# A change to a kernel

A Trainium2 kernel in raw Bass. Each change is traced through the code before it is run; then its result is given, and at the end why.

## The inputs

From the reference program:

~~~python
kernel_name = 'mk_gnn_resnorm_d1_gnn_r32_19520d'
_drawn_inputs = setup_inputs
def setup_inputs(seed: int=0):
    np.random.seed(seed)
    _w = jnp.asarray
    def _rec_inputs():
        import jax
        import jax.numpy as jnp
        _gk = jax.random.key(seed)
        x = -0.0008691 + 1 * jax.random.normal(jax.random.fold_in(_gk, 1), (3125, 64), jnp.float32)
        _s = jax.random.randint(jax.random.fold_in(_gk, 2), (25000,), 0, 3125, jnp.int32)
        _d = jax.random.randint(jax.random.fold_in(_gk, 3), (25000,), 0, 3125, jnp.int32)
        _loop = jnp.arange(3125, dtype=jnp.int32)
        src = jnp.concatenate([_s, _d, _loop])
        dst = jnp.concatenate([_d, _s, _loop])
        _o = jnp.argsort(dst, stable=True)
        src = src[_o]
        dst = dst[_o]
        edge_attr_8 = -0.000153872 + 1.00011 * jax.random.normal(jax.random.fold_in(_gk, 12), (53125, 8), jnp.float32)
        return (x, src, dst, edge_attr_8)
    x, src, dst, edge_attr_8 = _rec_inputs()
    def _L0_gnn_setup():
        import jax, jax.numpy as jnp
        import numpy as np
        N_NODES = 625
        N_EDGES = 31250
        C = 64
        H = 64
        N_BASIS = 8
        key = jax.random.key(seed)
        ks = jax.random.split(key, 10)
        def glorot(k, shape):
            fan_in, fan_out = (shape[0], shape[1])
            lim = np.sqrt(6.0 / (fan_in + fan_out)).astype(np.float32)
            return jax.random.uniform(k, shape, jnp.float32, -lim, lim)
        return {'p': jax.random.normal(ks[0], (N_NODES, C), jnp.float32), 'idx_i': jax.random.randint(ks[1], (N_EDGES,), 0, N_NODES), 'idx_j': jax.random.randint(ks[2], (N_EDGES,), 0, N_NODES), 'basis': jax.random.normal(ks[3], (N_EDGES, N_BASIS), jnp.float32), 'pp_W': glorot(ks[4], (C, C)), 'pp_b': jnp.zeros((C,), jnp.float32), 'pi_W1': glorot(ks[5], (2 * C, H)), 'pi_b1': jnp.zeros((H,), jnp.float32), 'pi_W2': glorot(ks[6], (H, H * N_BASIS)), 'ii_W': glorot(ks[7], (H, C)), 'ii_b': jnp.zeros((C,), jnp.float32)}
    _L0_gnn_all = _L0_gnn_setup()
    _L0_gnn_in = {k: v for k, v in _L0_gnn_all.items() if k in ('pp_W', 'pp_b', 'pi_W1', 'pi_b1', 'pi_W2', 'ii_W', 'ii_b')}
    del _L0_gnn_all
    return {'x': x, 'src': src, 'dst': dst, 'edge_attr_8': edge_attr_8, 'L0_gnn_pp_W': _L0_gnn_in['pp_W'], 'L0_gnn_pp_b': _L0_gnn_in['pp_b'], 'L0_gnn_pi_W1': _L0_gnn_in['pi_W1'], 'L0_gnn_pi_b1': _L0_gnn_in['pi_b1'], 'L0_gnn_pi_W2': _L0_gnn_in['pi_W2'], 'L0_gnn_ii_W': _L0_gnn_in['ii_W'], 'L0_gnn_ii_b': _L0_gnn_in['ii_b']}
def setup_inputs(seed=0):
    import zlib
    import numpy as np
    out = dict(_drawn_inputs(seed))
    spreads = {'L0_gnn_pp_b': (0.0, 0.1), 'L0_gnn_pi_b1': (0.0, 0.1), 'L0_gnn_ii_b': (0.0, 0.1)}
    factors = {}
    for name, (base, spread) in spreads.items():
        noise = np.random.default_rng([zlib.crc32(name.encode()), seed]).standard_normal(out[name].shape)
        drawn = base * np.exp(spread * noise) if base else spread * noise
        out[name] = jnp.asarray(drawn.astype(out[name].dtype))
    for name, factor in factors.items():
        out[name] = (out[name] * factor).astype(out[name].dtype)
    return out
~~~

## The kernel

This version passes the check below. Parts that the changes do not touch are left out, as marked.

~~~python
import concourse.bass as bass
from concourse import mybir
from contextlib import ExitStack
F32 = mybir.dt.float32
F16 = mybir.dt.float16
BF16 = mybir.dt.bfloat16
I32 = mybir.dt.int32
U32 = mybir.dt.uint32
ALU = mybir.AluOpType
ACT = mybir.ActivationFunctionType
AX = mybir.AxisListType
def gnn_residual_norm_kernel(nc, x, src, dst, basis, pp_w, pp_b, pi_w1, pi_b1, pi_w2, ii_w, ii_b, out):
    P = 128
    N, C = x.shape
    E = src.shape[0]
    NB = basis.shape[1]
    H = ii_w.shape[0]
    TG = 4
    DVE_TILE = 1
    TA = TG - 1
    TP = 2 * TG
    EP = P * TP
    PAIRS = -(-E // EP)
    GROUPS = 2 * PAIRS
    TILES = GROUPS * TG
    LAST = E - (PAIRS - 1) * EP
    LFULL, LREST = LAST // TP, LAST % TP
    assert PAIRS >= 4 and LFULL and LREST and C == H == 64
    HALF = (N + 1) // 2 + 1
    REST = N - HALF
    SB_COLS = HALF // 4
    assert HALF % 4 == 0 and SB_COLS <= 512
    BLK = -(-HALF // P)
    FULL = HALF // BLK
    HTAIL = (HALF - FULL * BLK, REST - FULL * BLK)
    USED = FULL + 1
    assert all(0 < n < BLK for n in HTAIL) and 96 <= FULL < P
    TABLE_CHUNKS = ((0, 8), (8, BLK))
    assert max(HTAIL) <= 8 and REST // BLK == FULL
    SPRAY = FULL // 16 * 16
    CHUNKS = [(lo, min(lo + 4, BLK)) for lo in range(0, BLK, 4)]
    b_parts_table = nc.dram_tensor("b_parts_table", (N + P, 2 * H), F16, kind="Internal").ap()
    a_table = nc.dram_tensor("a_table", (N, H), F32, kind="Internal").ap()
    b_table = nc.dram_tensor("b_table", (N + 1, H), F32, kind="Internal").ap()
    beyond_table = nc.dram_tensor("beyond_table", (PAIRS * EP,), F16, kind="Internal").ap()
    ctx = ExitStack()
    with ctx:
        def sb(name, shape, dt=F32):
            return ctx.enter_context(nc.sbuf_tensor(name, shape, dt))
        def sem(name):
            return ctx.enter_context(nc.semaphore(name))
        bank = [ctx.enter_context(nc.psum_tensor(f"bank{i}", [P, 512], F32)) for i in range(8)]
# ... lines 53 to 55 left out
        BASE = 256
        WIN = TG * P // 2
        index = sb("index", [P, 3, TILES], I32)
# ... lines 59 to 61 left out
        basis_sb = sb("basis_sb", [P, TILES, NB])
        x_sb = sb("x_sb", [P, 2, BLK, C])
# ... lines 64 to 68 left out
        iib_row = sb("iib_row", [P, C])
        iiw_sb = sb("iiw_sb", [H, C])
        ident = sb("ident", [P, P])
        node_i = sb("node_i", [P, HALF], I32)
        node_row = sb("node_row", [P, HALF], F16)
# ... lines 74 to 76 left out
        ab_sb = sb("ab_sb", [P, 2, 2, BLK, H])
# ... lines 78 to 82 left out
        src_f = sb("src_f", [P, TILES])
        upper = sb("upper", [P, TILES])
        valid = sb("valid", [P, TILES])
        dst_f = sb("dst_f", [P, TILES])
        base_row = sb("base_row", [1, PAIRS])
        beyond = sb("beyond", [P, TILES], F16)
# ... lines 89 to 92 left out
        flags = sb("flags", [1, GROUPS], I32)
        ones = sb("ones", [P, P])
        b_parts = sb("b_parts", [P, 2, BLK, 2, H], F16)
        place = sb("place", [P, TILES, 3])
# ... lines 97 to 106 left out
        prod = sb("prod", [P, 2, TG, NB + 1, C])
# ... lines 108 to 115 left out
        x_sum = sb("x_sum", [P, 2, BLK])
        xc = sb("xc", [P, 2, BLK, C])
        centre = sb("centre", [P, P])
        mean_of = sb("mean_of", [P, P])
        var = sb("var", [P, 2, BLK])
        std = sb("std", [P, 2, BLK])
        rstd = sb("rstd", [P, 2, BLK])
        eps = sb("eps", [P, 1])
        root_eps = sb("root_eps", [P, 1])
        s_index = sem("s_index")
        s_basis = sem("s_basis")
        s_iib = sem("s_iib")
        s_x = sem("s_x")
# ... lines 129 to 134 left out
        s_iota = sem("s_iota")
# ... lines 136 to 138 left out
        s_xc = sem("s_xc")
        s_p1 = sem("s_p1")
        s_th = sem("s_th")
        s_a_ps = sem("s_a_ps")
        s_b_ps = sem("s_b_ps")
        s_a = sem("s_a")
        s_b = sem("s_b")
        s_w2t = sem("s_w2t")
        s_w2c = sem("s_w2c")
        s_v = sem("s_v")
        s_vc = sem("s_vc")
        s_a_table = sem("s_a_table")
        s_b_table = sem("s_b_table")
        s_b_parts = sem("s_b_parts")
        s_b_parts_table = sem("s_b_parts_table")
        s_zeros = sem("s_zeros")
        s_edge_i = sem("s_edge_i")
        s_base = sem("s_base")
        s_beyond = sem("s_beyond")
        s_beyond_table = sem("s_beyond_table")
        s_outside = sem("s_outside")
        s_flags = sem("s_flags")
        extra = sem("extra")
# ... lines 162 to 165 left out
        windowed = sem("windowed")
# ... lines 167 to 188 left out
        s_centre = sem("s_centre")
# ... lines 190 to 194 left out
        stored = sem("stored")
        block = ctx.enter_context(nc.Block())
        def by_partition(t):
            return [t[h * HALF:h * HALF + FULL * BLK, :].rearrange("(p j) c -> p j c", j=BLK) for h in range(2)]
        def last_nodes(t, h):
            lo = h * HALF + FULL * BLK
            return t[lo:lo + HTAIL[h], :].rearrange("(o j) c -> o j c", o=1)
        first_x = x[0:USED * BLK, :].rearrange("(p j) c -> p j c", j=BLK)
        second_x = by_partition(x)[1]
        def write_table(eng, table, rows_of, h, ready, done):
            for lo, hi in TABLE_CHUNKS:
                eng.wait_ge(ready, (hi + 3) // 4)
                eng.dma_start(by_partition(table)[h][:, lo:hi, :], rows_of[0:FULL, h, lo:hi, :]).then_inc(done, 16)
                if lo == 0:
                    eng.dma_start(last_nodes(table, h), rows_of[FULL:USED, h, 0:HTAIL[h], :]).then_inc(done, 16)
        N_TABLE = 16 * 2 * (len(TABLE_CHUNKS) + 1)
        b_parts_rows = b_parts[:, :, :, :, :].rearrange("p h j a k -> p h j (a k)")
        @block.sync
        def _(sp):
            sp.dma_start(x_sb[0:SPRAY, 0, :, :], first_x[0:SPRAY, :, :]).then_inc(s_x, 16)
            sp.dma_start(x_sb[0:SPRAY, 1, :, :], second_x[0:SPRAY, :, :]).then_inc(s_x, 16)
            sp.dma_start(x_sb[SPRAY:USED, 0, :, :], first_x[SPRAY:USED, :, :]).then_inc(s_x, 16)
            sp.wait_ge(s_pre, 1)
            whole = (PAIRS - 1) * EP
            for i, v in ((2, dst), (0, src)):
                sp.dma_start(index[:, i, 0:TILES - TP].rearrange("p (q t) -> p q t", t=TP),
                             v[0:whole].rearrange("(q p t) -> p q t", p=P, t=TP)).then_inc(s_index, 16)
                sp.dma_start(index[0:LFULL, i, TILES - TP:TILES],
                             v[whole:E - LREST].rearrange("(p t) -> p t", t=TP)).then_inc(s_index, 16)
                sp.dma_start(index[LFULL:LFULL + 1, i, TILES - TP:TILES - TP + LREST],
                             v[E - LREST:E].rearrange("(p t) -> p t", p=1)).then_inc(s_index, 16)
            def load_beyond(i):
                sp.dma_start(win_beyond[:, :], beyond_table[bass.ds(i * EP, EP)].rearrange("(o e) -> o e", o=1).to_broadcast([P, EP])
                             ).then_inc(win_beyond_loaded, 16)
            def load_rows(i):
                first = sp.value_load(index[0:1, 2, bass.ds(TP * i, 1)], min_val=0, max_val=N - 1)
                sp.dma_start(win_rows[:, :, :].rearrange("p a k -> p (a k)"), b_parts_table[bass.ds(first, P), :]
                             ).then_inc(win_rows_loaded, 16)
            sp.wait_ge(s_beyond, 1)
            table = beyond_table.rearrange("(q p t) -> p q t", p=P, t=TP)
            by_pair = beyond[:, :].rearrange("p (q t) -> p q t", t=TP)
            sp.dma_start(table[:, 0:2, :], by_pair[:, 0:2, :]).then_inc(s_beyond_table, 16)
            sp.dma_start(table[:, 2:PAIRS, :], by_pair[:, 2:PAIRS, :]).then_inc(s_beyond_table, 16)
            write_table(sp, a_table, ab_sb[:, 0], 0, s_a, s_a_table)
            sp.wait_ge(s_beyond_table, 32)
            load_beyond(0)
            for h in range(2):
                write_table(sp, b_parts_table, b_parts_rows, h, s_b_parts, s_b_parts_table)
            sp.wait_ge(s_zeros, 1)
            sp.dma_start(b_parts_table[N:N + P, :], zeros[:, 0:2 * H].bitcast(F16)).then_inc(s_b_parts_table, 16)
            sp.dma_start(b_table[N:N + 1, :], zeros[0:1, 0:2 * H].bitcast(F32)).then_inc(s_b_table, 16)
            sp.dma_start(basis_sb[:, 0:TILES - TP, :].rearrange("p (q t) b -> p q (t b)", t=TP),
                         basis[0:whole, :].rearrange("(q p t) b -> p q (t b)", p=P, t=TP)).then_inc(s_basis, 16)
            sp.dma_start(basis_sb[0:LFULL, TILES - TP:TILES, :],
                         basis[whole:E - LREST, :].rearrange("(p t) b -> p t b", t=TP)).then_inc(s_basis, 16)
            sp.dma_start(basis_sb[LFULL:LFULL + 1, TILES - TP:TILES - TP + LREST, :],
                         basis[E - LREST:E, :].rearrange("(p t) b -> p t b", p=1)).then_inc(s_basis, 16)
            sp.wait_ge(s_index, 16 * 6)
            sp.wait_ge(s_b_parts_table, N_TABLE + 16)
            load_rows(0)
            write_table(sp, b_table, ab_sb[:, 1], 0, s_b, s_b_table)
            def load_window(i):
                sp.wait_ge(win_hot_ready, i)
                load_beyond(i)
                sp.wait_ge(windowed, 2 * i)
                load_rows(i)
            with sp.Fori(1, PAIRS) as i:
                load_window(i)
            for q, (lo, hi) in enumerate(CHUNKS):
                sp.wait_ge(normed, q + 1)
                for h, whole in enumerate(by_partition(out)):
                    sp.dma_start(whole[:, lo:hi, :], y[0:FULL, h, lo:hi, :]).then_inc(stored, 16)
                    if lo == 0:
                        sp.dma_start(last_nodes(out, h), y[FULL:USED, h, 0:HTAIL[h], :]).then_inc(stored, 16)
            sp.wait_ge(stored, 16 * (2 * len(CHUNKS) + 2))
        @block.gpsimd
        def _(pool):
            pool.memset(w_diag[:, :, :], 0.0)
            pool.memset(w1_diag[:, :, :, :], 0.0).then_inc(s_wclear, 1)
# ... lines 274 to 281 left out
            def fetch(slot, i, done, **how):
                for t in range(TG):
                    pool.indirect_dma_start(
                        rows[:, slot, t, :], None, (a_table, b_table)[i][:, :],
                        bass.IndirectOffsetOnAxis(stage[:, slot, i, t:t + 1].bitcast(U32), 0), **how
                    ).then_inc(done, 16)
            def gather(g, pair, slot, first):
                pool.wait_ge(staged, g + 1)
                if not first:
                    pool.wait_ge(h_added, g - 1)
                pool.sem_inc(pool_turns, 1)
                fetch(slot, 0, gathered[slot])
                outside_here = pool.value_load(flags[0:1, bass.ds(g, 1)], min_val=0, max_val=P * TG)
                with pool.If(outside_here > 0):
                    pool.wait_ge(gathered[slot], TG * 16 * (pair + 1))
                    pool.sem_inc(pool_turns, 1)
                    fetch(slot, 1, extra, compute_op=ALU.add)
                    pool.reg_add(extra_due, extra_due, TG * 16)
                    pool.wait_ge(extra, extra_due)
                pool.sem_inc(rows_whole, 1)
# ... lines 302 to 316 left out
            pool.reg_mov(extra_due, 0)
            pool.wait_ge(s_flags, 1)
            pool.wait_ge(s_a_table, N_TABLE)
            pool.wait_ge(s_b_table, N_TABLE + 16)
            gather(0, 0, 0, True)
            gather(1, 0, 1, True)
            gather(2, 1, 0, False)
# ... lines 324 to 336 left out
        def _(dve):
            v = nc.vector
            step = [0]
            def chain(inst):
                step[0] += 1
                inst.then_inc(s_dve, 1)
                dve.wait_ge(s_dve, step[0])
            v.memset(index[:, :, TILES - TP:TILES], 0)
            v.memset(basis_sb[:, TILES - TP:TILES, :], 0.0).then_inc(s_pre, 1)
            v.memset(zeros[:, :], 0.0).then_inc(s_zeros, 1)
            v.memset(ones[:, :], 1.0)
            v.memset(eps[:, :], 1e-5)
            v.memset(agg[:, HALF:USED * BLK], 0.0)
            dve.wait_ge(s_x, 16 * 6)
            for lo, hi in CHUNKS:
                v.tensor_copy(x_pairs[0:USED, lo:hi, :, :].rearrange("p j h c -> p h j c"), x_sb[0:USED, :, lo:hi, :]).then_inc(s_pairs, 1)
            dve.wait_ge(s_ident, 2)
            v.tensor_copy(ident16[:, :], ident[:, :])
            dve.wait_ge(s_index, 16 * 6)
            v.tensor_copy(base_row[:, :], index[0:1, 2, 0:TILES:TP]).then_inc(s_base, 1)
            chain(v.tensor_copy(dst_f[:, :], index[:, 2, :]))
            for b, (lo, hi) in enumerate(CHUNKS):
                dve.wait_ge(s_xt, b + 1)
                v.tensor_copy(x_turned[:, lo * USED:hi * USED], bank[b][:, 0:(hi - lo) * USED]).then_inc(s_xc, 1)
            dve.wait_ge(s_edge_i, 2)
            v.tensor_scalar(valid[:, :], edge_i[:, :], float(E), None, ALU.is_lt)
            v.tensor_tensor(beyond[:, :].rearrange("p (q t) -> p q t", t=TP),
                                  dst_f[:, :].rearrange("p (q t) -> p q t", t=TP),
                                  bank[3][:, BASE:BASE + PAIRS].unsqueeze(2).to_broadcast([P, PAIRS, TP]), ALU.subtract
                                  ).then_inc(s_beyond, 1)
# ... lines 367 to 375 left out
                            op=ALU.add).then_inc(s_outside, 1)
            chain(v.tensor_tensor(from_n[:, :], from_n[:, :], inside[:, :], ALU.mult))
            chain(v.tensor_tensor(index[:, 1, :], from_n[:, :], dst_f[:, :], ALU.add))
            def stage_index(g, slot):
                v.tensor_copy(stage[:, slot, :, :], index[:, 0:2, bass.ds(TG * g, TG)]).then_inc(staged, 1)
            stage_index(0, 0)
            stage_index(1, 1)
            def window_one_hot(i, first):
                dve.wait_ge(win_beyond_loaded, 16 * (i + 1))
                if not first:
                    dve.wait_ge(windowed, 2 * i)
                v.tensor_scalar(win_hot[:, :, :].rearrange("n p t -> n (p t)"), win_beyond[:, :], lane[:, 0:1], None,
                                ALU.is_equal).then_inc(win_hot_ready, 1)
            dve.wait_ge(s_w1, 16 * 3)
            for q, (lo, hi) in enumerate(CHUNKS):
                dve.wait_ge(s_a_ps, q + 1)
                v.tensor_tensor(ab_sb[0:USED, 0, :, lo:hi, :],
                                bank[q][0:USED, 0:(hi - lo) * P].rearrange("p (j h c) -> p h j c", h=2, c=H),
                                b1_row[0:USED, :, :].unsqueeze(2).to_broadcast([USED, 2, hi - lo, H]), ALU.add).then_inc(s_a, 1)
            window_one_hot(0, True)
            v.tensor_copy(flags[:, :], bank[3][0:1, BASE:BASE + GROUPS]).then_inc(s_flags, 1)
            for q, (lo, hi) in enumerate(CHUNKS):
                dve.wait_ge(s_b, q + 1)
                v.tensor_tensor(b_parts[0:USED, :, lo:hi, 1, :], ab_sb[0:USED, 1, :, lo:hi, :], b_parts[0:USED, :, lo:hi, 0, :],
                                ALU.subtract).then_inc(s_b_parts, 1)
            dve.wait_ge(s_w2t, 1)
            v.tensor_copy(w2_turned[:, :, :, :],
                          bank[4][0:H, :].rearrange("j (b k) -> j b k", k=H).unsqueeze(2).to_broadcast([H, NB, 2, H])
                          ).then_inc(s_w2c, 1)
            dve.wait_ge(s_v, 1)
            chain(v.tensor_copy(v_f[:, :], bank[5][:, :]))
            chain(v.tensor_copy(v_parts[:, 0, :], v_f[:, :]))
            v.tensor_tensor(v_parts[:, 1, :], v_f[:, :], v_parts[:, 0, :], ALU.subtract).then_inc(s_vc, 1)
            dve.wait_ge(s_iota, 1)
            v.tensor_copy(node_row[:, :], node_i[:, :])
            chain(v.tensor_copy(src_f[:, :], index[:, 0, :]))
            chain(v.tensor_scalar(upper[:, :], src_f[:, :], float(HALF), None, ALU.is_ge))
            v.scalar_tensor_tensor(out=place[:, :, 0], in0=upper[:, :], scalar=-float(HALF), in1=src_f[:, :],
                                   op0=ALU.mult, op1=ALU.add)
            chain(v.tensor_tensor(place[:, :, 2], upper[:, :], valid[:, :], ALU.mult))
            chain(v.tensor_tensor(place[:, :, 1], valid[:, :], place[:, :, 2], ALU.subtract))
            chain(v.memset(mean_of[:, :], 0.0))
            for h in range(2):
                last = v.memset(mean_of[64 * h:64 * h + 64, C * h:C * h + C], 1.0 / C)
            chain(last)
            v.tensor_tensor(centre[:, :], ident[:, :], mean_of[:, :], ALU.subtract).then_inc(s_centre, 1)
            chain(v.tensor_reduce(x_sum[0:USED, :, :], x_sb[0:USED, :, :, :], axis=AX.X, op=ALU.add))
            chain(v.scalar_tensor_tensor(out=xc[0:USED, :, :, :].rearrange("p h j c -> p (h j) c"),
                                         in0=x_sum[0:USED, :, :].rearrange("p h j -> p (h j)").unsqueeze(2).to_broadcast([USED, 2 * BLK, C]),
                                         scalar=-1.0 / C, in1=x_sb[0:USED, :, :, :].rearrange("p h j c -> p (h j) c"),
                                         op0=ALU.mult, op1=ALU.add))
            chain(v.tensor_scalar(xc[0:USED, :, :, :], xc[0:USED, :, :, :], 2.0, None, ALU.mult))
            dve.wait_ge(s_basis, 16 * 3)
            dve.wait_ge(s_iib, 16)
            chain(v.tensor_copy(prod[:, :, :, NB, :].rearrange("p s t c -> p (s t) c"),
                                iib_row[:, :].unsqueeze(1).to_broadcast([P, 2 * TG, C])))
            def take_h(g, pair, slot, stage_next):
                dve.wait_ge(gathered[slot], TG * 16 * (pair + 1))
                dve.wait_ge(rows_whole, g + 1)
                if stage_next:
                    stage_index(g + 2, slot)
                dve.wait_ge(windowed, g + 1)
                v.tensor_tensor(h_sb[:, slot, :, :], rows[:, slot, :, :],
                                turn_ps[slot][:, WIN:WIN + TG * H].rearrange("p (t k) -> p t k", k=H),
                                ALU.add).then_inc(h_added, 1)
                v.tensor_copy(basis_g[:, slot, :, :], basis_sb[:, bass.ds(TG * g, TG), :])
                dve.wait_ge(h_added, g + 1)
                v.tensor_copy(h_parts[:, slot, :, 0, :], h_sb[:, slot, :, :]).then_inc(h_high, 1)
                dve.wait_ge(h_high, g + 1)
                v.tensor_tensor(h_parts[:, slot, :, 1, :], h_sb[:, slot, :, :], h_parts[:, slot, :, 0, :],
                                ALU.subtract).then_inc(h_ready, 1)
            def products(g, slot):
                dve.wait_ge(hv_ready, TG * g + DVE_TILE + 1)
                v.tensor_tensor(prod[:, slot, DVE_TILE, 0:NB, :],
                                hv_ps[DVE_TILE % 2][:, :].rearrange("p (b c) -> p b c", c=C),
                                basis_g[:, slot, DVE_TILE, :].unsqueeze(2).to_broadcast([P, NB, C]),
                                ALU.mult).then_inc(dve_products, 1)
            def sum_products(g, slot):
                dve.wait_ge(act_products, TA * (g + 1))
                dve.wait_ge(dve_products, g + 1)
                v.tensor_reduce(z_sb[:, slot, :, :], prod[:, slot, :, :, :].rearrange("p t b c -> p t c b"),
                                axis=AX.X, op=ALU.add).then_inc(z_ready, 1)
            def one_hots(g, slot, first):
                if not first:
                    dve.wait_ge(parts_ready, g - 1)
                v.tensor_copy(place_g[:, slot, :, :], place[:, bass.ds(TG * g, TG), :]).then_inc(placed, 1)
                dve.wait_ge(placed, g + 1)
                if not first:
                    dve.wait_ge(scattered, TG * (g - 1))
                for t in range(TG):
                    v.tensor_scalar(onehot[:, slot, t, :], node_row[:, :], place_g[:, slot, t, 0:1], None,
                                    ALU.is_equal).then_inc(onehot_ready, 1)
            def group(g, pair, slot, first, more=True):
                take_h(g, pair, slot, more)
                if slot == 1 and more:
                    window_one_hot(pair + 1, False)
                sum_products(g - 1, 1 - slot)
                products(g, slot)
                one_hots(g - 1, 1 - slot, first)
            take_h(0, 0, 0, True)
            products(0, 0)
            for g in (1, 2, 3):
                group(g, g // 2, g % 2, g < 3)
            with dve.Fori(2, PAIRS - 1) as i:
                for slot in range(2):
                    group(2 * i + slot, i, slot, False)
            for g in (GROUPS - 2, GROUPS - 1):
                group(g, PAIRS - 1, g % 2, False, more=False)
            sum_products(GROUPS - 1, 1)
            one_hots(GROUPS - 1, 1, False)
            for b in (0, 2):
                dve.wait_ge(sums_done, b + 1)
                v.tensor_copy(agg[:, b * SB_COLS:(b + 1) * SB_COLS], sums_ps[b][:, 0:SB_COLS]).then_inc(agg_ready, 1)
            for q, (lo, hi) in enumerate(CHUNKS):
# ... lines 490 to 504 left out
        def _(act):
            a = nc.scalar
            act.dma_start(x_sb[SPRAY:FULL, 1, :, :], second_x[SPRAY:FULL, :, :]).then_inc(s_x, 16)
            act.dma_start(x_sb[FULL:USED, 1, 0:HTAIL[1], :], last_nodes(x, 1)).then_inc(s_x, 16)
            act.dma_start(x_sb[FULL:USED, 1, HTAIL[1]:BLK, :], x[0:BLK - HTAIL[1], :].rearrange("(o j) c -> o j c", o=1)).then_inc(s_x, 16)
            act.wait_ge(s_wclear, 1)
            for h in range(2):
                part = slice(64 * h, 64 * h + 64)
                act.dma_start(w_diag[part, h, :], pp_w[:, :]).then_inc(s_w, 16)
# ... lines 514 to 525 left out
            for q, (lo, hi) in enumerate(CHUNKS):
                act.wait_ge(s_b_ps, q + 1)
                b_ps = bank[4 + q][0:USED, 0:(hi - lo) * P].rearrange("p (j h c) -> p h j c", h=2, c=H)
                a.activation(ab_sb[0:USED, 1, :, lo:hi, :], b_ps, ACT.Copy)
                a.activation(b_parts[0:USED, :, lo:hi, 0, :], b_ps, ACT.Copy).then_inc(s_b, 1)
            write_table(act, b_table, ab_sb[:, 1], 1, s_b, s_b_table)
            act.dma_start(iib_row[:, :], ii_b.rearrange("(o c) -> o c", o=1).to_broadcast([P, C])).then_inc(s_iib, 16)
            def copy_h(g, slot):
                act.wait_ge(h_transposed, g + 1)
                a.activation(h_turned[:, slot, :, :], turn_ps[slot][:, 0:TG * P // 2].bitcast(F16).rearrange("p (t e) -> p t e", e=P),
                             ACT.Copy).then_inc(h_copied, 1)
            def products(g, slot, t):
                act.wait_ge(hv_ready, TG * g + t + 1)
                for b in range(NB):
                    last = a.activation(prod[:, slot, t, b, :], hv_ps[t % 2][:, b * C:(b + 1) * C], ACT.Copy,
                                        scale=basis_g[:, slot, t, b:b + 1])
                last.then_inc(act_products, 1)
            def messages(g, slot, first):
                act.wait_ge(z_ready, g + 1)
                if not first:
                    act.wait_ge(parts_ready, g - 1)
                a.activation(msg[:, slot, :, :], z_sb[:, slot, :, :], ACT.Tanh)
                a.activation(split[:, slot, :, 0, :], z_sb[:, slot, :, :], ACT.Tanh).then_inc(activated, 1)
            def group(g, slot, first_messages, back=True):
                copy_h(g, slot)
                for t in range(TG):
                    if t != DVE_TILE:
                        products(g, slot, t)
                    if t == 0 and back:
                        messages(g - 1, 1 - slot, first_messages)
# ... lines 556 to 574 left out
        def _(pe):
            m = nc.tensor
            pe.wait_ge(s_ident, 2)
            for j in range(BLK):
                if j % 4 == 0:
                    pe.wait_ge(s_pairs, j // 4 + 1)
                last = m.transpose(bank[j // 4][:, (j % 4) * USED:(j % 4 + 1) * USED],
                                   x_pairs[0:USED, j, :, :].rearrange("p h c -> p (h c)"), ident[0:USED, 0:USED])
                if j == BLK - 1:
                    pe.wait_ge(s_base, 1)
                    last = m.matmul(bank[3][:, BASE:BASE + PAIRS], ones[0:1, :], base_row[:, :], start=True, stop=True)
                if j % 4 == 3 or j == BLK - 1:
                    last.then_inc(s_xt, 1)
            pe.wait_ge(s_w, 16 * 4)
            for b, (lo, hi) in enumerate(CHUNKS):
                pe.wait_ge(s_xc, b + 1)
                m.matmul(bank[4 + b][:, 0:(hi - lo) * USED], w_diag[:, :, :].rearrange("p h c -> p (h c)"),
                         x_turned[:, lo * USED:hi * USED], start=True, stop=True).then_inc(s_p1, 1)
            pe.wait_ge(s_w1, 16 * 3)
            for i, ready in enumerate((s_a_ps, s_b_ps)):
                for j in range(BLK):
                    pe.wait_ge(s_th, j // 4 + 1 if i == 0 else len(CHUNKS))
# ... lines 597 to 605 left out
            pe.wait_ge(s_w2, 16 * 2)
            pe.wait_ge(s_a, len(CHUNKS))
            pe.wait_ge(s_b, len(CHUNKS))
            pe.wait_ge(s_flags, 1)
            w2_b = w2_sb[:, :].rearrange("k (j b) -> k b j", b=NB)
            for b in range(NB):
                last = m.transpose(bank[4][0:H, b * H:(b + 1) * H], w2_b[:, b, :], ident[0:H, 0:H])
# ... lines 613 to 622 left out
            def transpose_h(g, slot):
                pe.wait_ge(h_ready, g + 1)
                for t in range(TG):
                    last = m.transpose(turn_ps[slot][:, t * P // 2:(t + 1) * P // 2].bitcast(F16),
                                       h_parts[:, slot, t, :, :].rearrange("p a k -> p (a k)"), ident16[:, :])
                last.then_inc(h_transposed, 1)
# ... lines 629 to 654 left out
            def window_rows(g, pair, slot):
                pe.wait_ge(win_hot_ready, pair + 1)
                pe.wait_ge(win_rows_loaded, 16 * (pair + 1))
                for t in range(TG):
                    for part in range(2):
                        last = m.matmul(turn_ps[slot][:, WIN + t * H:WIN + (t + 1) * H], win_hot[:, :, TG * slot + t],
                                        win_rows[:, part, :], start=(part == 0), stop=(part == 1))
                last.then_inc(windowed, 1)
            def group(g, pair, slot, first=False, back=True, more=True):
                transpose_h(g, slot)
                for t in range(TG):
                    if back and t != 1:
                        scatter_tile(g - 2, slot, max(t - 1, 0))
                    times_v(g, slot, t, first)
                    if t == 1 and more:
                        window_rows(g + 1, pair + slot, 1 - slot)
                if back:
                    scatter_tile(g - 2, slot, TG - 1)
# ... lines 673 to 692 left out
_INS = ['x', 'src', 'dst', 'edge_attr_8', 'L0_gnn_pp_W', 'L0_gnn_pp_b', 'L0_gnn_pi_W1', 'L0_gnn_pi_b1',
        'L0_gnn_pi_W2', 'L0_gnn_ii_W', 'L0_gnn_ii_b']
def kernel(**inputs):
# ... lines 696 to 701 left out
    for name in _INS:
        a = _np.ascontiguousarray(inputs[name])
        arrays[f"in_{name}_dram"] = a
        args.append(nc.dram_tensor(f"in_{name}_dram", a.shape, _mybir.dt.from_np(a.dtype), kind="ExternalInput").ap())
    shape = inputs['x'].shape
    args.append(nc.dram_tensor("out_0_dram", tuple(shape), _mybir.dt.float32, kind="ExternalOutput").ap())
# ... lines 708 to 711 left out
~~~

## The check

Each version is built for the chip and then run in the instruction-level simulator with its race detector on. The run must end, and the outputs must be finite and agree with the reference within bounds. A version can fail by a data race, a semaphore race, a deadlock, NaN or inf, wrong values, a read of memory that it has not written, or a refusal by the build. The simulator fills memory that was never written with NaN and refuses most reads of bytes that still belong to an earlier tile.

## Change 1, to the kernel above

~~~diff
--- before.py
+++ after.py
@@ -24,6 +24,7 @@
     GROUPS = 2 * PAIRS
     TILES = GROUPS * TG
     LAST = E - (PAIRS - 1) * EP
+    EARLY = 2
     LFULL, LREST = LAST // TP, LAST % TP
     assert PAIRS >= 4 and LFULL and LREST and C == H == 64
     HALF = (N + 1) // 2 + 1
@@ -122,7 +123,9 @@
         rstd = sb("rstd", [P, 2, BLK])
         eps = sb("eps", [P, 1])
         root_eps = sb("root_eps", [P, 1])
-        s_index = sem("s_index")
+        s_dst = sem("s_dst")
+        s_src = sem("s_src")
+        s_first_basis = sem("s_first_basis")
         s_basis = sem("s_basis")
         s_iib = sem("s_iib")
         s_x = sem("s_x")
@@ -142,6 +145,7 @@
         s_a_ps = sem("s_a_ps")
         s_b_ps = sem("s_b_ps")
         s_a = sem("s_a")
+        s_b_high = sem("s_b_high")
         s_b = sem("s_b")
         s_w2t = sem("s_w2t")
         s_w2c = sem("s_w2c")
@@ -154,7 +158,10 @@
         s_zeros = sem("s_zeros")
         s_edge_i = sem("s_edge_i")
         s_base = sem("s_base")
+        s_base_ps = sem("s_base_ps")
+        s_eps = sem("s_eps")
         s_beyond = sem("s_beyond")
+        s_first_beyond = sem("s_first_beyond")
         s_beyond_table = sem("s_beyond_table")
         s_outside = sem("s_outside")
         s_flags = sem("s_flags")
@@ -216,13 +223,16 @@
             sp.dma_start(x_sb[SPRAY:USED, 0, :, :], first_x[SPRAY:USED, :, :]).then_inc(s_x, 16)
             sp.wait_ge(s_pre, 1)
             whole = (PAIRS - 1) * EP
-            for i, v in ((2, dst), (0, src)):
+            for i, v, done in ((2, dst, s_dst), (0, src, s_src)):
                 sp.dma_start(index[:, i, 0:TILES - TP].rearrange("p (q t) -> p q t", t=TP),
-                             v[0:whole].rearrange("(q p t) -> p q t", p=P, t=TP)).then_inc(s_index, 16)
+                             v[0:whole].rearrange("(q p t) -> p q t", p=P, t=TP)).then_inc(done, 16)
                 sp.dma_start(index[0:LFULL, i, TILES - TP:TILES],
-                             v[whole:E - LREST].rearrange("(p t) -> p t", t=TP)).then_inc(s_index, 16)
+                             v[whole:E - LREST].rearrange("(p t) -> p t", t=TP)).then_inc(done, 16)
                 sp.dma_start(index[LFULL:LFULL + 1, i, TILES - TP:TILES - TP + LREST],
-                             v[E - LREST:E].rearrange("(p t) -> p t", p=1)).then_inc(s_index, 16)
+                             v[E - LREST:E].rearrange("(p t) -> p t", p=1)).then_inc(done, 16)
+            by_pair = basis_sb[:, :, :].rearrange("p (q t) b -> p q (t b)", t=TP)
+            basis_by_pair = basis[0:whole, :].rearrange("(q p t) b -> p q (t b)", p=P, t=TP)
+            sp.dma_start(by_pair[:, 0:EARLY, :], basis_by_pair[:, 0:EARLY, :]).then_inc(s_first_basis, 16)
             def load_beyond(i):
                 sp.dma_start(win_beyond[:, :], beyond_table[bass.ds(i * EP, EP)].rearrange("(o e) -> o e", o=1).to_broadcast([P, EP])
                              ).then_inc(win_beyond_loaded, 16)
@@ -232,24 +242,18 @@
                              ).then_inc(win_rows_loaded, 16)
             sp.wait_ge(s_beyond, 1)
             table = beyond_table.rearrange("(q p t) -> p q t", p=P, t=TP)
-            by_pair = beyond[:, :].rearrange("p (q t) -> p q t", t=TP)
-            sp.dma_start(table[:, 0:2, :], by_pair[:, 0:2, :]).then_inc(s_beyond_table, 16)
-            sp.dma_start(table[:, 2:PAIRS, :], by_pair[:, 2:PAIRS, :]).then_inc(s_beyond_table, 16)
+            beyond_by_pair = beyond[:, :].rearrange("p (q t) -> p q t", t=TP)
+            sp.dma_start(table[:, 0:EARLY, :], beyond_by_pair[:, 0:EARLY, :]).then_inc(s_first_beyond, 16)
+            sp.dma_start(table[:, EARLY:PAIRS, :], beyond_by_pair[:, EARLY:PAIRS, :]).then_inc(s_beyond_table, 16)
             write_table(sp, a_table, ab_sb[:, 0], 0, s_a, s_a_table)
-            sp.wait_ge(s_beyond_table, 32)
+            sp.wait_ge(s_first_beyond, 16)
             load_beyond(0)
             for h in range(2):
                 write_table(sp, b_parts_table, b_parts_rows, h, s_b_parts, s_b_parts_table)
             sp.wait_ge(s_zeros, 1)
             sp.dma_start(b_parts_table[N:N + P, :], zeros[:, 0:2 * H].bitcast(F16)).then_inc(s_b_parts_table, 16)
             sp.dma_start(b_table[N:N + 1, :], zeros[0:1, 0:2 * H].bitcast(F32)).then_inc(s_b_table, 16)
-            sp.dma_start(basis_sb[:, 0:TILES - TP, :].rearrange("p (q t) b -> p q (t b)", t=TP),
-                         basis[0:whole, :].rearrange("(q p t) b -> p q (t b)", p=P, t=TP)).then_inc(s_basis, 16)
-            sp.dma_start(basis_sb[0:LFULL, TILES - TP:TILES, :],
-                         basis[whole:E - LREST, :].rearrange("(p t) b -> p t b", t=TP)).then_inc(s_basis, 16)
-            sp.dma_start(basis_sb[LFULL:LFULL + 1, TILES - TP:TILES - TP + LREST, :],
-                         basis[E - LREST:E, :].rearrange("(p t) b -> p t b", p=1)).then_inc(s_basis, 16)
-            sp.wait_ge(s_index, 16 * 6)
+            sp.wait_ge(s_dst, 16 * 3)
             sp.wait_ge(s_b_parts_table, N_TABLE + 16)
             load_rows(0)
             write_table(sp, b_table, ab_sb[:, 1], 0, s_b, s_b_table)
@@ -258,12 +262,23 @@
                 load_beyond(i)
                 sp.wait_ge(windowed, 2 * i)
                 load_rows(i)
-            with sp.Fori(1, PAIRS) as i:
+            cuts = [EARLY + (PAIRS - 1 - EARLY) * n // 3 for n in range(4)]
+            for n, (lo, hi) in enumerate(zip(cuts, cuts[1:])):
+                if n:
+                    sp.wait_ge(windowed, n)
+                sp.dma_start(by_pair[:, lo:hi, :], basis_by_pair[:, lo:hi, :]).then_inc(s_basis, 16)
+            sp.dma_start(basis_sb[0:LFULL, TILES - TP:TILES, :],
+                         basis[whole:E - LREST, :].rearrange("(p t) b -> p t b", t=TP)).then_inc(s_basis, 16)
+            sp.dma_start(basis_sb[LFULL:LFULL + 1, TILES - TP:TILES - TP + LREST, :],
+                         basis[E - LREST:E, :].rearrange("(p t) b -> p t b", p=1)).then_inc(s_basis, 16)
+            load_window(1)
+            sp.wait_ge(s_beyond_table, 16)
+            with sp.Fori(2, PAIRS) as i:
                 load_window(i)
             for q, (lo, hi) in enumerate(CHUNKS):
                 sp.wait_ge(normed, q + 1)
-                for h, whole in enumerate(by_partition(out)):
-                    sp.dma_start(whole[:, lo:hi, :], y[0:FULL, h, lo:hi, :]).then_inc(stored, 16)
+                for h, rows_out in enumerate(by_partition(out)):
+                    sp.dma_start(rows_out[:, lo:hi, :], y[0:FULL, h, lo:hi, :]).then_inc(stored, 16)
                     if lo == 0:
                         sp.dma_start(last_nodes(out, h), y[FULL:USED, h, 0:HTAIL[h], :]).then_inc(stored, 16)
             sp.wait_ge(stored, 16 * (2 * len(CHUNKS) + 2))
@@ -294,6 +309,7 @@
                 outside_here = pool.value_load(flags[0:1, bass.ds(g, 1)], min_val=0, max_val=P * TG)
                 with pool.If(outside_here > 0):
                     pool.wait_ge(gathered[slot], TG * 16 * (pair + 1))
+                    pool.wait_ge(s_b_table, N_TABLE + 16)
                     pool.sem_inc(pool_turns, 1)
                     fetch(slot, 1, extra, compute_op=ALU.add)
                     pool.reg_add(extra_due, extra_due, TG * 16)
@@ -317,7 +333,6 @@
             pool.reg_mov(extra_due, 0)
             pool.wait_ge(s_flags, 1)
             pool.wait_ge(s_a_table, N_TABLE)
-            pool.wait_ge(s_b_table, N_TABLE + 16)
             gather(0, 0, 0, True)
             gather(1, 0, 1, True)
             gather(2, 1, 0, False)
@@ -341,25 +356,26 @@
                 step[0] += 1
                 inst.then_inc(s_dve, 1)
                 dve.wait_ge(s_dve, step[0])
+            v.memset(eps[:, :], 1e-5).then_inc(s_eps, 1)
             v.memset(index[:, :, TILES - TP:TILES], 0)
             v.memset(basis_sb[:, TILES - TP:TILES, :], 0.0).then_inc(s_pre, 1)
             v.memset(zeros[:, :], 0.0).then_inc(s_zeros, 1)
             v.memset(ones[:, :], 1.0)
-            v.memset(eps[:, :], 1e-5)
             v.memset(agg[:, HALF:USED * BLK], 0.0)
             dve.wait_ge(s_x, 16 * 6)
             for lo, hi in CHUNKS:
                 v.tensor_copy(x_pairs[0:USED, lo:hi, :, :].rearrange("p j h c -> p h j c"), x_sb[0:USED, :, lo:hi, :]).then_inc(s_pairs, 1)
             dve.wait_ge(s_ident, 2)
             v.tensor_copy(ident16[:, :], ident[:, :])
-            dve.wait_ge(s_index, 16 * 6)
-            v.tensor_copy(base_row[:, :], index[0:1, 2, 0:TILES:TP]).then_inc(s_base, 1)
-            chain(v.tensor_copy(dst_f[:, :], index[:, 2, :]))
             for b, (lo, hi) in enumerate(CHUNKS):
                 dve.wait_ge(s_xt, b + 1)
                 v.tensor_copy(x_turned[:, lo * USED:hi * USED], bank[b][:, 0:(hi - lo) * USED]).then_inc(s_xc, 1)
+            dve.wait_ge(s_dst, 16 * 3)
+            v.tensor_copy(base_row[:, :], index[0:1, 2, 0:TILES:TP]).then_inc(s_base, 1)
+            chain(v.tensor_copy(dst_f[:, :], index[:, 2, :]))
             dve.wait_ge(s_edge_i, 2)
             v.tensor_scalar(valid[:, :], edge_i[:, :], float(E), None, ALU.is_lt)
+            dve.wait_ge(s_base_ps, 1)
             v.tensor_tensor(beyond[:, :].rearrange("p (q t) -> p q t", t=TP),
                                   dst_f[:, :].rearrange("p (q t) -> p q t", t=TP),
                                   bank[3][:, BASE:BASE + PAIRS].unsqueeze(2).to_broadcast([P, PAIRS, TP]), ALU.subtract
@@ -376,6 +392,7 @@
                             op=ALU.add).then_inc(s_outside, 1)
             chain(v.tensor_tensor(from_n[:, :], from_n[:, :], inside[:, :], ALU.mult))
             chain(v.tensor_tensor(index[:, 1, :], from_n[:, :], dst_f[:, :], ALU.add))
+            dve.wait_ge(s_src, 16 * 3)
             def stage_index(g, slot):
                 v.tensor_copy(stage[:, slot, :, :], index[:, 0:2, bass.ds(TG * g, TG)]).then_inc(staged, 1)
             stage_index(0, 0)
@@ -392,12 +409,13 @@
                 v.tensor_tensor(ab_sb[0:USED, 0, :, lo:hi, :],
                                 bank[q][0:USED, 0:(hi - lo) * P].rearrange("p (j h c) -> p h j c", h=2, c=H),
                                 b1_row[0:USED, :, :].unsqueeze(2).to_broadcast([USED, 2, hi - lo, H]), ALU.add).then_inc(s_a, 1)
+            v.tensor_copy(flags[:, :], bank[3][0:1, BASE:BASE + GROUPS]).then_inc(s_flags, 1)
+            for q, (lo, hi) in enumerate(CHUNKS):
+                dve.wait_ge(s_b_high, q + 1)
+                v.tensor_tensor(b_parts[0:USED, :, lo:hi, 1, :],
+                                bank[4 + q][0:USED, 0:(hi - lo) * P].rearrange("p (j h c) -> p h j c", h=2, c=H),
+                                b_parts[0:USED, :, lo:hi, 0, :], ALU.subtract).then_inc(s_b_parts, 1)
             window_one_hot(0, True)
-            v.tensor_copy(flags[:, :], bank[3][0:1, BASE:BASE + GROUPS]).then_inc(s_flags, 1)
-            for q, (lo, hi) in enumerate(CHUNKS):
-                dve.wait_ge(s_b, q + 1)
-                v.tensor_tensor(b_parts[0:USED, :, lo:hi, 1, :], ab_sb[0:USED, 1, :, lo:hi, :], b_parts[0:USED, :, lo:hi, 0, :],
-                                ALU.subtract).then_inc(s_b_parts, 1)
             dve.wait_ge(s_w2t, 1)
             v.tensor_copy(w2_turned[:, :, :, :],
                           bank[4][0:H, :].rearrange("j (b k) -> j b k", k=H).unsqueeze(2).to_broadcast([H, NB, 2, H])
@@ -406,29 +424,6 @@
             chain(v.tensor_copy(v_f[:, :], bank[5][:, :]))
             chain(v.tensor_copy(v_parts[:, 0, :], v_f[:, :]))
             v.tensor_tensor(v_parts[:, 1, :], v_f[:, :], v_parts[:, 0, :], ALU.subtract).then_inc(s_vc, 1)
-            dve.wait_ge(s_iota, 1)
-            v.tensor_copy(node_row[:, :], node_i[:, :])
-            chain(v.tensor_copy(src_f[:, :], index[:, 0, :]))
-            chain(v.tensor_scalar(upper[:, :], src_f[:, :], float(HALF), None, ALU.is_ge))
-            v.scalar_tensor_tensor(out=place[:, :, 0], in0=upper[:, :], scalar=-float(HALF), in1=src_f[:, :],
-                                   op0=ALU.mult, op1=ALU.add)
-            chain(v.tensor_tensor(place[:, :, 2], upper[:, :], valid[:, :], ALU.mult))
-            chain(v.tensor_tensor(place[:, :, 1], valid[:, :], place[:, :, 2], ALU.subtract))
-            chain(v.memset(mean_of[:, :], 0.0))
-            for h in range(2):
-                last = v.memset(mean_of[64 * h:64 * h + 64, C * h:C * h + C], 1.0 / C)
-            chain(last)
-            v.tensor_tensor(centre[:, :], ident[:, :], mean_of[:, :], ALU.subtract).then_inc(s_centre, 1)
-            chain(v.tensor_reduce(x_sum[0:USED, :, :], x_sb[0:USED, :, :, :], axis=AX.X, op=ALU.add))
-            chain(v.scalar_tensor_tensor(out=xc[0:USED, :, :, :].rearrange("p h j c -> p (h j) c"),
-                                         in0=x_sum[0:USED, :, :].rearrange("p h j -> p (h j)").unsqueeze(2).to_broadcast([USED, 2 * BLK, C]),
-                                         scalar=-1.0 / C, in1=x_sb[0:USED, :, :, :].rearrange("p h j c -> p (h j) c"),
-                                         op0=ALU.mult, op1=ALU.add))
-            chain(v.tensor_scalar(xc[0:USED, :, :, :], xc[0:USED, :, :, :], 2.0, None, ALU.mult))
-            dve.wait_ge(s_basis, 16 * 3)
-            dve.wait_ge(s_iib, 16)
-            chain(v.tensor_copy(prod[:, :, :, NB, :].rearrange("p s t c -> p (s t) c"),
-                                iib_row[:, :].unsqueeze(1).to_broadcast([P, 2 * TG, C])))
             def take_h(g, pair, slot, stage_next):
                 dve.wait_ge(gathered[slot], TG * 16 * (pair + 1))
                 dve.wait_ge(rows_whole, g + 1)
@@ -472,10 +467,23 @@
                 sum_products(g - 1, 1 - slot)
                 products(g, slot)
                 one_hots(g - 1, 1 - slot, first)
+            dve.wait_ge(s_first_basis, 16)
             take_h(0, 0, 0, True)
+            dve.wait_ge(s_iota, 1)
+            v.tensor_copy(node_row[:, :], node_i[:, :])
+            chain(v.tensor_copy(src_f[:, :], index[:, 0, :]))
+            chain(v.tensor_scalar(upper[:, :], src_f[:, :], float(HALF), None, ALU.is_ge))
+            v.scalar_tensor_tensor(out=place[:, :, 0], in0=upper[:, :], scalar=-float(HALF), in1=src_f[:, :],
+                                   op0=ALU.mult, op1=ALU.add)
+            chain(v.tensor_tensor(place[:, :, 2], upper[:, :], valid[:, :], ALU.mult))
+            chain(v.tensor_tensor(place[:, :, 1], valid[:, :], place[:, :, 2], ALU.subtract))
+            dve.wait_ge(s_iib, 16)
+            chain(v.tensor_copy(prod[:, :, :, NB, :].rearrange("p s t c -> p (s t) c"),
+                                iib_row[:, :].unsqueeze(1).to_broadcast([P, 2 * TG, C])))
             products(0, 0)
             for g in (1, 2, 3):
                 group(g, g // 2, g % 2, g < 3)
+            dve.wait_ge(s_basis, 16 * 5)
             with dve.Fori(2, PAIRS - 1) as i:
                 for slot in range(2):
                     group(2 * i + slot, i, slot, False)
@@ -483,6 +491,17 @@
                 group(g, PAIRS - 1, g % 2, False, more=False)
             sum_products(GROUPS - 1, 1)
             one_hots(GROUPS - 1, 1, False)
+            chain(v.memset(mean_of[:, :], 0.0))
+            for h in range(2):
+                last = v.memset(mean_of[64 * h:64 * h + 64, C * h:C * h + C], 1.0 / C)
+            chain(last)
+            v.tensor_tensor(centre[:, :], ident[:, :], mean_of[:, :], ALU.subtract).then_inc(s_centre, 1)
+            chain(v.tensor_reduce(x_sum[0:USED, :, :], x_sb[0:USED, :, :, :], axis=AX.X, op=ALU.add))
+            chain(v.scalar_tensor_tensor(out=xc[0:USED, :, :, :].rearrange("p h j c -> p (h j) c"),
+                                         in0=x_sum[0:USED, :, :].rearrange("p h j -> p (h j)").unsqueeze(2).to_broadcast([USED, 2 * BLK, C]),
+                                         scalar=-1.0 / C, in1=x_sb[0:USED, :, :, :].rearrange("p h j c -> p (h j) c"),
+                                         op0=ALU.mult, op1=ALU.add))
+            chain(v.tensor_scalar(xc[0:USED, :, :, :], xc[0:USED, :, :, :], 2.0, None, ALU.mult))
             for b in (0, 2):
                 dve.wait_ge(sums_done, b + 1)
                 v.tensor_copy(agg[:, b * SB_COLS:(b + 1) * SB_COLS], sums_ps[b][:, 0:SB_COLS]).then_inc(agg_ready, 1)
@@ -507,6 +526,8 @@
             act.dma_start(x_sb[SPRAY:FULL, 1, :, :], second_x[SPRAY:FULL, :, :]).then_inc(s_x, 16)
             act.dma_start(x_sb[FULL:USED, 1, 0:HTAIL[1], :], last_nodes(x, 1)).then_inc(s_x, 16)
             act.dma_start(x_sb[FULL:USED, 1, HTAIL[1]:BLK, :], x[0:BLK - HTAIL[1], :].rearrange("(o j) c -> o j c", o=1)).then_inc(s_x, 16)
+            act.wait_ge(s_eps, 1)
+            a.activation(root_eps[:, :], eps[:, :], ACT.Tanh)
             act.wait_ge(s_wclear, 1)
             for h in range(2):
                 part = slice(64 * h, 64 * h + 64)
@@ -526,8 +547,10 @@
             for q, (lo, hi) in enumerate(CHUNKS):
                 act.wait_ge(s_b_ps, q + 1)
                 b_ps = bank[4 + q][0:USED, 0:(hi - lo) * P].rearrange("p (j h c) -> p h j c", h=2, c=H)
-                a.activation(ab_sb[0:USED, 1, :, lo:hi, :], b_ps, ACT.Copy)
-                a.activation(b_parts[0:USED, :, lo:hi, 0, :], b_ps, ACT.Copy).then_inc(s_b, 1)
+                a.activation(b_parts[0:USED, :, lo:hi, 0, :], b_ps, ACT.Copy).then_inc(s_b_high, 1)
+            for q, (lo, hi) in enumerate(CHUNKS):
+                b_ps = bank[4 + q][0:USED, 0:(hi - lo) * P].rearrange("p (j h c) -> p h j c", h=2, c=H)
+                a.activation(ab_sb[0:USED, 1, :, lo:hi, :], b_ps, ACT.Copy).then_inc(s_b, 1)
             write_table(act, b_table, ab_sb[:, 1], 1, s_b, s_b_table)
             act.dma_start(iib_row[:, :], ii_b.rearrange("(o c) -> o c", o=1).to_broadcast([P, C])).then_inc(s_iib, 16)
             def copy_h(g, slot):
@@ -580,9 +603,6 @@
                     pe.wait_ge(s_pairs, j // 4 + 1)
                 last = m.transpose(bank[j // 4][:, (j % 4) * USED:(j % 4 + 1) * USED],
                                    x_pairs[0:USED, j, :, :].rearrange("p h c -> p (h c)"), ident[0:USED, 0:USED])
-                if j == BLK - 1:
-                    pe.wait_ge(s_base, 1)
-                    last = m.matmul(bank[3][:, BASE:BASE + PAIRS], ones[0:1, :], base_row[:, :], start=True, stop=True)
                 if j % 4 == 3 or j == BLK - 1:
                     last.then_inc(s_xt, 1)
             pe.wait_ge(s_w, 16 * 4)
@@ -590,6 +610,10 @@
                 pe.wait_ge(s_xc, b + 1)
                 m.matmul(bank[4 + b][:, 0:(hi - lo) * USED], w_diag[:, :, :].rearrange("p h c -> p (h c)"),
                          x_turned[:, lo * USED:hi * USED], start=True, stop=True).then_inc(s_p1, 1)
+                if b == 1:
+                    pe.wait_ge(s_base, 1)
+                    pe.wait_ge(s_xc, len(CHUNKS))
+                    m.matmul(bank[3][:, BASE:BASE + PAIRS], ones[0:1, :], base_row[:, :], start=True, stop=True).then_inc(s_base_ps, 1)
             pe.wait_ge(s_w1, 16 * 3)
             for i, ready in enumerate((s_a_ps, s_b_ps)):
                 for j in range(BLK):
@@ -606,6 +630,7 @@
             pe.wait_ge(s_w2, 16 * 2)
             pe.wait_ge(s_a, len(CHUNKS))
             pe.wait_ge(s_b, len(CHUNKS))
+            pe.wait_ge(s_b_parts, len(CHUNKS))
             pe.wait_ge(s_flags, 1)
             w2_b = w2_sb[:, :].rearrange("k (j b) -> k b j", b=NB)
             for b in range(NB):
~~~

### Trace

1. Hunks in order.
 - `EARLY = 2`. `s_index` splits into `s_dst` and `s_src`. New semaphores: `s_first_basis`, `s_b_high`, `s_base_ps`, `s_eps`, `s_first_beyond`.
 - SP: index loads signal two semaphores; basis pairs 0-1 load early; the beyond store has two semaphores; the other basis loads move after `load_rows(0)`, cut in three; `load_window(1)` is peeled.
 - Pool: the `s_b_table` wait moves into the `If`.
 - DVE: `eps` memset first; `base_row` and `dst_f` after the `x_turned` copies; new waits on `s_base_ps` and `s_src`; `b_parts` low half read from banks 4-7; `place`, `prod` bias and `node_row` after `take_h(0)`; `centre` and `xc` after the loop.
 - ACT: a Tanh of `eps` into `root_eps`; `b_parts` copies first, `ab_sb` copies second.
 - PE: base matmul moves into the `s_xc` loop; wait on `s_b_parts` added.

2. Sizes. N=3125, E=53125, EP=1024, PAIRS=52, GROUPS=104, TILES=416, LAST=901, LFULL=112, LREST=5. HALF=1564, BLK=13, FULL=120, USED=121, HTAIL=(4,1). CHUNKS are (0,4),(4,8),(8,12),(12,13). N_TABLE=96.

3. Index loads. Each of `s_dst` and `s_src` receives three DMAs, 48, and every printed wait is for 48. SP reads `index[0:1, 2, ...]` in `load_rows` after `s_dst`. DVE reads plane 2 for `base_row` and `dst_f` after `s_dst`, and plane 0 first in `stage_index(0, 0)`, after `dve.wait_ge(s_src, 16 * 3)`. The later `src_f` copy follows on the same queue. Lines 367 to 375 are left out and are not guessed at.

4. Basis. `cuts` is 2, 2+49//3=18, 2+98//3=34, 51. The DMAs cover pairs 2-17, 18-33, 34-50, then the 112 rows and the one row of pair 51: five, 80, equal to `16 * 5`. Pairs 0-1 are tiles 0-15. `take_h(0)` and groups 1, 2, 3 read tiles 0-3 up to 12-15, covered by `s_first_basis`. Group 4 is the first trip of `Fori(2, 51)`, after the 80. The final groups 102-103 read tiles 408-415, also after it. The tail memset is ahead of `s_pre`, which SP waits for.

5. Do the cut waits stall SP? Cut 1 waits `windowed` 1, from `window_rows(0)`, which needs `win_hot_ready` 1 and `win_rows_loaded` 16. `load_rows(0)` is already issued and `window_one_hot(0, True)` needs only `load_beyond(0)`, also issued. Cut 2 waits `windowed` 2, which PE issues in group 0 at t=1, after `h_ready` 1. That needs `take_h(0)`: `gathered`, `rows_whole` 1, `windowed` 1 and `s_first_basis`, none of them behind the cuts. `times_v` is left out. `load_window(1)` then needs `win_hot_ready` 1 and `windowed` 2, both met. DVE's wait for 80 stands after group 3, whose waits reach `load_beyond(2)`: group 3 calls `window_one_hot(2)`, waiting `win_beyond_loaded` 48. SP gets there by `win_hot_ready` 2, from DVE group 1. Group 2 needs `win_rows_loaded` 32, from the peeled call. No ring forms. Trip i=51 waits `win_hot_ready` 51 and `windowed` 102, from pair 50.

6. Beyond table. `table[:, 0:EARLY, :]` fills flat elements 0-2047. `load_beyond(0)` and `load_beyond(1)` read 0-1023 and 1024-2047, both after `s_first_beyond` 16. Pairs 2 on are read after `sp.wait_ge(s_beyond_table, 16)`, which one DMA meets. The second store may be in flight during the early reads, but its bytes start at 2048.

7. Pool. `b_table` gets three DMAs from SP, three from ACT, one of zeros: 112 = N_TABLE+16. The `If` body is where `fetch(slot, 1, ...)` reads it; the first fetch reads `a_table`, still waited for. Can `rows_whole` 1 then be held by a DVE-dependent store? SP's half needs `s_b` and the earlier `s_b_parts`; ACT's half needs `s_b`. Both are raised before DVE enters `take_h(0)`.

8. Base matmul. The last transposes fill `bank[3][:, 0:121]`, and DVE copies them at `s_xc` 4. PE now waits `s_base` and `s_xc` 4, then writes columns 256-307 with `start=True`. The Trainium skill's PSUM page says such a matmul clears bits, not data, across the bank; nothing is accumulating there. DVE waits `s_base_ps` before reading those columns. `ones` is written earlier on the DVE queue than `base_row`, whose increment PE waits for. DVE reaches `base_row` only after all four `x_turned` copies, which need transposes issued before the p1 loop, so no cycle. The next bank 3 writers, the a and flags matmuls, lie in left-out lines 597 to 605, so their wait against the `beyond` read cannot be checked.

9. ACT's b copies. First loop: `b_parts` high halves, `s_b_high` 1 to 4. DVE q waits `s_b_high` q+1, so its SBUF operand is complete; the other operand, `bank[4 + q]`, is the single PSUM input the skill allows VectorE. The value equals the former `ab_sb` copy. SP stores `b_parts` on `s_b_parts`, which follows both halves. `s_b` follows the `ab_sb` writes.

10. Is DVE's read of bank 4+q apart from ACT's second read of it? ACT's second loop has no wait, so nothing orders the two reads. The Trainium skill's PSUM page counts ScalarE-read with VectorE-read on one bank and quadrant as a collision on silicon. Estimated timing: ACT takes about 570 ns per full chunk and begins its second loop about 2 µs after its first copy starts, while DVE, if ready, finishes bank 4 well before that and stays ahead. If DVE arrives late, overlap is possible. Both accesses only read, so no bytes depend on the order; a detector reports this only if it treats read against read as a bank conflict. The code does not settle that, so it remains the chief risk.

11. Reuse of banks 4 and 5. PE transposes `w2` into bank 4 after `s_b` 4 and the new `pe.wait_ge(s_b_parts, len(CHUNKS))`. Both ACT's and DVE's reads are therefore done first. The wait cannot ring: DVE raises `s_b_parts` before it waits `s_w2t`.

12. `flags`. The copy moves ahead of `window_one_hot(0, True)`, still behind `s_a_ps` 4 and the a adds. Its producer is left out, but the removed neighbour `window_one_hot` waited only on `win_beyond_loaded`, raised by a DMA that SP issues after `s_a` 4, which DVE itself raises behind the same `s_a_ps` 4, so no needed order left with it.

13. Moved DVE blocks. `place` and `node_row` are first read in `one_hots(0)` inside group 1; the `chain` on `place[:, :, 1]` precedes it. `prod[..., NB, :]` is first read in `sum_products(0)`; ACT meanwhile writes rows 0 to NB-1 of `prod`, different bytes. `iib_row` comes from ACT's DMA, issued ahead of `copy_h`. `chain` uses a Python count, and every moved `chain` lies outside `Fori`, so its numbers match at run time.

14. `centre` and `xc` now come after `one_hots(GROUPS - 1, 1, False)`. The printed lines show no reader before the end; the PE wait for `s_centre` is in left-out lines. `x_sb` has no printed rewrite.

15. `root_eps`. ACT waits `s_eps` 1, raised by the first DVE memset, so `eps` is written before the read. Tanh of 1e-5 is finite.

16. Weighing. Counts, first reads and ring tests all close. The riskiest new access is DVE's read of `bank[4 + q]` beside ACT's second read; data is protected by `s_b_high` and by PE's `s_b_parts` wait, leaving only an unordered pair of reads. The forecast is a pass, with a bank-conflict report as the next likeliest result.

Verdict before the run: it passes the check (chance of passing: 71 in 100).

### Result

The version failed with a data race.

~~~text
PsumBankConflict: PSUM bank conflict (core 0): DVE READ(bank4) and the earlier Activation READ(bank4) both use PSUM bank 4, partitions 0-31, and nothing orders them: the earlier instruction is Activation instruction #25 and engine DVE is only synchronized with Activation instructions through #21.
Prior Instruction I-1110 : ACT Activation out=[dt.float32@ab_sb_set+1664:[[3328, 121], [832, 2], [1, 256]]] in=[dt.float32@bank4_set:[[512, 121], [64, 2], [128, 4], [1, 64]], 0, 1, 0] func=ActivationFunctionType.Copy  update:S[s_b]++1
Current Instruction I-722 : DVE TensorTensor wait:S[s_b_high]>=1 out=[dt.float16@b_parts_set+64:[[3328, 121], [1664, 2], [128, 4], [1, 64]]] in=[dt.float32@bank4_set:[[512, 121], [64, 2], [128, 4], [1, 64]], dt.float16@b_parts_set:[[3328, 121], [1664, 2], [128, 4], [1, 64]]] op=AluOpType.subtract  update:S[s_b_parts]++1
~~~

## Trying a fix

Step 10: Activation #25 is the second loop's bank 4 copy, updating `s_b`. DVE's subtract waits `s_b_high` 1, hence is synchronized only through #21, the first copy. ACT needs a wait for `s_b_parts` q+1 before each second copy; delaying DVE to `s_b` would undo the early subtract.

~~~diff
--- before.py
+++ after.py
@@ -550,4 +550,5 @@
                 a.activation(b_parts[0:USED, :, lo:hi, 0, :], b_ps, ACT.Copy).then_inc(s_b_high, 1)
             for q, (lo, hi) in enumerate(CHUNKS):
+                act.wait_ge(s_b_parts, q + 1)
                 b_ps = bank[4 + q][0:USED, 0:(hi - lo) * P].rearrange("p (j h c) -> p h j c", h=2, c=H)
                 a.activation(ab_sb[0:USED, 1, :, lo:hi, :], b_ps, ACT.Copy).then_inc(s_b, 1)
~~~

The wait orders each chunk as ACT's high copy, DVE's subtract, then ACT's `ab_sb` copy, for banks 4 to 7. DVE raises `s_b_parts` four times, and its printed waits before that loop never name `s_b`, so no ring shows. What remains is a second fault hidden by the first: the moved base matmul in bank 3, whose later writers are in left-out lines, or the added `root_eps` write. Both look likely to be ordered. Chance of passing: 80 in 100.

The patched version failed with a semaphore race.

~~~text
SemaphoreRace: The program ends on core 0 but no engine of the core is ordered after these semaphore increments. Wait for each on core 0 before the program ends (a plain Pool drain also waits for Pool's own DMAs):
  semaphore $129 s_b_table: Activation (I-1119) (incremented it to 16), Activation (I-1120) (incremented it to 32), Activation (I-1122) (incremented it to 48), 3 more, and last SP (I-106) (incremented it to 112)
~~~

### A second try, on top of the first

The first try's cause was right: the bank 4 conflict is gone, and a fault that it hid now shows. Change 1 removed Pool's unconditional `pool.wait_ge(s_b_table, N_TABLE + 16)` and put it inside `with pool.If(outside_here > 0)`. A run that skips that body has no printed wait for the `b_table` stores. The message's seven increments are ACT's three to 48, "3 more", and SP's last to 112; the code has three stores from ACT, three from SP and SP's row of zeros, 7 * 16 = 112. The repair must supply one wait for 112 on every path before the end. Beside SP's last wait, for `stored`, it keeps the first gathers free of `b_table`, while the wait in the `If` still guards the fetch. The other new semaphores have unconditional printed waits for their totals.

~~~diff
--- before.py
+++ after.py
@@ -283,4 +283,5 @@
                         sp.dma_start(last_nodes(out, h), y[FULL:USED, h, 0:HTAIL[h], :]).then_inc(stored, 16)
             sp.wait_ge(stored, 16 * (2 * len(CHUNKS) + 2))
+            sp.wait_ge(s_b_table, N_TABLE + 16)
         @block.gpsimd
         def _(pool):
~~~

SP now stands after all seven stores whether or not any `If` body runs. The count is 96 + 16 = 112, which the stores reach without help from anything behind this wait, so it cannot ring. The message lists only `s_b_table`, so no other unfinished semaphore is expected. The remaining risk is a wrong value or a check of the outputs that comes after this one; the traced data paths give no sign of either. Chance of passing: 93 in 100.

The patched version passed the check.

The passing run confirms both added orders together; no run tested the `s_b_table` wait without the ACT wait, and the patched version was not run on a chip. The patch cures both faults. It gives up ACT's freedom to make a chunk's `ab_sb` copy before DVE's subtract. PE's `pe.wait_ge(s_b_parts, len(CHUNKS))` is now implied by its `s_b` wait. No printed line calls for another mend.

## Why change 1 failed

The Trainium skill's PSUM page decides the first fault: two engines may not use one bank and quadrant unordered, reads against reads included. Before the change DVE waited for `s_b`, raised after both ACT copies, and read `ab_sb`, not the bank.

The second rule is the check's own: some engine must be ordered after every DMA's increment before the program ends, and the message reports that none was. Pool's wait outside the `If` had supplied that order whatever `flags` held. Each `If` body holds the wait for 112, so the message also shows that no `If` body ran.

On a chip, overlapping reads would do harm: the page measured ScalarE-read with VectorE-read raising `PSUM_COLLISION` on 20 of 20 executes, with mostly wrong read data.

The trace in hindsight. Step 10 found the exact pair and wrote "nothing orders the two reads"; it kept the pair as "the chief risk", yet the forecast was a pass. It assumed that "Both accesses only read, so no bytes depend on the order". The page it cited says the opposite: colliding readers mostly get wrong data.

The step also offered an estimate, DVE "stays ahead", as protection. Time estimates order nothing, and the message names the ACT read as the earlier access.

Step 9 checked the operands, the value and the stores but not the order of the two bank reads, and step 16 wrote "data is protected" for an unordered pair of reads. Step 11 is true of PE, but its wait does nothing between ACT and DVE.

Step 7 counted `s_b_table` and placed the wait where the reads are, but did not ask who waits when the `If` body is skipped. The first try's forecast named bank 3 and `root_eps` as the possible hidden faults and missed it too.

Printed lines sufficed for each: the second ACT loop contains no wait, and after the change the only printed wait on `s_b_table` stands inside the `If`.

To carry over. When a change makes an engine access a PSUM bank, or moves an access past the semaphore that another engine waits for, find the wait that orders the two engines' accesses to the same bank and quadrant; read against read needs one too, and an estimated time does not replace it. When a wait for DMAs moves into a conditional body, check that on the path which skips the body some engine is still ordered after the full count before the program ends.
